# A change to a kernel

A Trainium2 kernel in raw Bass. Each change is traced through the code before it is run; then its result is given, and at the end why.

## The inputs

The reference program's inputs, by name, type and shape:

~~~text
x: float32 [2, 1024, 256]
ctx_1024: float32 [2, 154, 256]
fside_Bx16xSxS2_0: float32 [2, 16, 1024, 154]
mask_Bx16xSxS2_bk1: bool [2, 16, 1024, 154]
L0_attn_W_to: float32 [128, 256]
L0_attn_log_decay: float32 [64]
L0_attn_frequencies: float32 [64]
L0_attn_W_from: float32 [256, 128]
L0_attn_ln1_g: float32 [256]
L0_attn_ln1_b: float32 [256]
L0_attn_ln3_g: float32 [256]
L0_attn_ln3_b: float32 [256]
L0_attn_W_ffn1: float32 [1024, 256]
L0_attn_b_ffn1: float32 [1024]
L0_attn_W_ffn2: float32 [256, 1024]
L0_attn_b_ffn2: float32 [256]
L0_xattn_Wq: float32 [256, 256]
L0_xattn_bq: float32 [256]
L0_xattn_Wk: float32 [256, 256]
L0_xattn_bk: float32 [256]
L0_xattn_Wv: float32 [256, 256]
L0_xattn_bv: float32 [256]
L0_xattn_Wo: float32 [256, 256]
L0_xattn_bo: float32 [256]
L0_ffn_w1: float32 [1024, 256]
L0_ffn_conv_w: float32 [1024, 1, 3]
L0_ffn_conv_b: float32 [1024]
L0_ffn_w2: float32 [256, 1024]
L1_attn_Q: float32 [64, 256, 16]
L1_attn_K: float32 [64, 256, 16]
L1_attn_V: float32 [64, 256, 16]
L1_attn_W: float32 [256, 64, 16]
L1_xattn_q_weights: float32 [256, 16, 64]
L1_xattn_k_weights: float32 [256, 16, 64]
L1_xattn_v_weights: float32 [256, 16, 64]
L1_xattn_g_weights: float32 [256, 16, 64]
L1_xattn_g_bias: float32 [16, 64]
L1_xattn_o_weights: float32 [16, 64, 256]
L1_xattn_o_bias: float32 [256]
L1_ffn_w_gate: float32 [768, 256]
L1_ffn_w_up: float32 [768, 256]
L1_ffn_w_down: float32 [256, 768]
~~~

## The kernel

This version passes the check below. Parts that the changes do not touch are left out, as marked.

~~~python
from contextlib import ExitStack
import numpy as np
import concourse.bass as bass
from concourse import mybir
F32 = mybir.dt.float32
F32R = mybir.dt.float32r
BF16 = mybir.dt.bfloat16
U8 = mybir.dt.uint8
ALU = mybir.AluOpType
ACT = mybir.ActivationFunctionType
AX = mybir.AxisListType
P = 128
B, S, D = 2, 1024, 256
N = B * S
NT = N // P
BT = S // P
DC = D // P
S2 = 154
KT = S2 - P
H = 16
HP = H // 2
# ... lines 22 to 27 left out
NEG = -1.0e30
QMAX = 32767.0
LANES = 4
WIDE = 2
class Signals:
    def __init__(self, nc, ctx):
        self.nc, self.ctx, self.made = nc, ctx, {}
    def __call__(self, name):
        if name not in self.made:
            self.made[name] = self.ctx.enter_context(self.nc.semaphore(name.replace(".", "_")))
        return self.made[name]
class Waiter:
    def __init__(self, eng, signal):
        self.eng, self.sem, self.met = eng, signal, {}
    def wait_ge(self, name, value):
        if value > self.met.get(name, 0):
            self.met[name] = value
            self.eng.wait_ge(self.sem(name), value)
class Order:
    def __init__(self):
        self.steps, self.number, self.count = [], {}, {}
    def add(self, *steps):
        for step in steps:
            kind = step[0]
            self.count[kind] = self.count.get(kind, 0) + 1
            self.number[step] = self.count[kind]
            self.steps.append(step)
    def at(self, *step):
        return self.number[step]
    def meet(self):
        self.add(("meet", self.count.get("meet", 0)))
def together(*chains):
    chains = [iter(c) for c in chains]
    while chains:
        for c in list(chains):
            step = next(c, None)
            if step is None:
                chains.remove(c)
            else:
                yield step
def weave(first, second, lead=0, spare=0, heavy=1, cost=1.0):
    n, m = len(first), len(second)
    spent = lambda j: min(j, heavy) * cost + max(0, j - heavy)
    i = j = 0
    while i < n or j < m:
        if j >= m or (i < n and (i - lead) * spent(m) <= spent(j) * (n - spare - lead)):
            yield first[i]
            i += 1
        else:
            yield second[j]
            j += 1
class Kernel:
    pass
def rows(x, n=P):
# ... lines 82 to 87 stand in the diff
    yield ("stats", L, T)
    yield ("aggr", L, T)
    yield ("unit", L, T)
    if L < 7:
        yield ("turn", L, T)
        yield ("put", L, T)
    else:
        yield ("store", T)
def norm_vector(e, w, k):
    sem, at = k.sem, k.order.at
    def src(L, T):
        return k.xt(T) if L == 0 else k.r4[:, lane_of(L, T), :]
    def stats(L, T):
        if L:
            w.wait_ge("ln.r", at("r", L, T))
        e.bn_stats(k.st6[:, lane_of(L, T), :], src(L, T)).then_inc(sem("ln.stats"), 1)
    def aggr(L, T):
        w.wait_ge("ln.stats", at("stats", L, T))
        e.bn_aggr(k.mv[:, lane_of(L, T), :], k.st6[:, lane_of(L, T), :]).then_inc(sem("ln.aggr"), 1)
    def unit(L, T):
        lane = lane_of(L, T)
        w.wait_ge("ln.rstd", at("aggr", L, T))
        if L in (0, 1):
            w.wait_ge("ln.turn", k.turn_before.get((L, T), 0))
        if L == 7 and T >= LANES:
            w.wait_ge(f"store{lane}", 16 * (T // LANES))
        dst = k.xs4[:, lane, :] if L in (0, 1, 7) else k.xt(T)
        e.tensor_scalar(dst, src(L, T), k.mv[:, lane, 0:1], k.rstd[:, lane, 1:2], ALU.subtract, ALU.mult).then_inc(sem("ln.unit"), 1)
    return {"stats": stats, "aggr": aggr, "unit": unit}
def norm_pool(e, w, k):
    sem, at = k.sem, k.order.at
    def aggr(L, T):
        rs = k.rstd[:, lane_of(L, T), :]
        w.wait_ge("ln.aggr", at("aggr", L, T))
        e.tensor_scalar(rs[:, 0:1], k.mv[:, lane_of(L, T), 1:2], 1e-5, None, ALU.add).then_inc(sem("ln.eps"), 1)
        w.wait_ge("ln.eps", at("aggr", L, T))
        e.tensor_tensor(rs[:, 1:2], rs[:, 0:1], k.neghalf[:, :], ALU.pow).then_inc(sem("ln.rstd"), 1)
    return {"aggr": aggr}
def norm_tensor(e, w, k):
    sem, at = k.sem, k.order.at
# ... lines 128 to 151 stand in the diff
    sem = k.sem
    def flip(n):
        kind, srcs, dst, bank, by = k.flips[n]
        if kind == "spectral":
            w.wait_ge("ident", 1)
            w.wait_ge("load.spectral", 16 * 12)
        if kind == "ffn":
            w.wait_ge("load.ffn", 32)
        if kind == "context":
            w.wait_ge("load.context", 32)
        if kind == "x0":
            w.wait_ge("load.x0", 16 * 8)
            w.wait_ge("tails", 1)
        if kind == "w1i":
            w.wait_ge("identb", 1)
            w.wait_ge("tern.scalar", 5)
        if kind == "w2i":
            w.wait_ge("tern.scalar", 6)
        if kind == "qkv":
            w.wait_ge("load.causal", 16 * 4)
        if kind == "wz":
            w.wait_ge("wzp", 2)
        if kind in ("gate", "up", "down"):
# ... lines 175 to 192 stand in the diff
        if k.flips[n][4] != "scalar":
            return
        dst, src = flip_source(k, n)
        w.wait_ge("flip.turn", at("flip", n))
        e.copy(dst, src).then_inc(sem("flip.scalar"), 1)
    return {"flip": flip}
def flips_vector(e, w, k):
    sem, at = k.sem, k.order.at
    def flip(n):
        if k.flips[n][4] != "vector":
            return
        dst, src = flip_source(k, n)
        w.wait_ge("flip.turn", at("flip", n))
        e.tensor_copy(dst, src).then_inc(sem("flip.vector"), 1)
    return {"flip": flip}
def opening_tiles(k, sb, sc):
# ... lines 209 to 212 left out
    k.vr = sb("vr", [P, S], scope=sc)
    k.vi = sb("vi", [P, S], scope=sc)
# ... lines 215 to 223 left out
    k.ct = sb("ct", [P, B, D], scope=sc)
# ... lines 225 to 246 left out
def opening_sync(e, w, k):
    sem, a = k.sem, k.a
    def open_():
        e.dma_start(k.X[:, :].rearrange("p (t d) -> p t d", d=D), a["x"].rearrange("b (t p) d -> p (b t) d", p=P)).then_inc(sem("load.x"), 16)
# ... lines 251 to 255 left out
        e.dma_start(k.ct[0:KT, :, :], a["ctx_1024"][:, P:S2, :].rearrange("b k d -> k b d")).then_inc(sem("load.context"), 16)
# ... lines 257 to 262 left out
def opening_scalar(e, w, k):
    sem, a = k.sem, k.a
# ... lines 265 to 282 left out
    def spectrum(n):
        sl = slice(n * 512, (n + 1) * 512)
# ... lines 285 to 288 left out
def opening_vector(e, w, k):
    sem = k.sem
    def open_():
        w.wait_ge("ident", 1)
        e.tensor_copy(k.identb[:, :], k.ident[:, :]).then_inc(sem("identb"), 1)
# ... lines 294 to 312 left out
    def spectrum(n):
        sl = slice(n * 512, (n + 1) * 512)
# ... lines 315 to 321 left out
        for dst, col in ((first[:, :, 0], 8), (first[:, :, 3], 8), (second[:, :, 0], 12), (second[:, :, 3], 7)):
            e.tensor_scalar(dst, dst, k.par[:, col:col + 1], None, ALU.add)
    return {"open": open_, "spectrum": spectrum, "coefficients": coefficients}
def opening_pool(e, w, k):
    sem = k.sem
    def open_():
        e.memset(k.ident[:, :], 0.0).then_inc(sem("zeroed"), 1)
        w.wait_ge("zeroed", 1)
        e.affine_select(out=k.ident[:, :], in_=k.ident[:, :], compare_op=ALU.not_equal, fill=1.0,
                        base=0, pattern=[[-1, P]], channel_multiplier=1).then_inc(sem("ident"), 1)
# ... lines 332 to 336 left out
    sem = k.sem
# ... lines 338 to 345 left out
def recurrence_order(k):
# ... lines 347 to 386 left out
    for c in range(1, BT):
        rest = network_order(c - 1)
# ... lines 389 to 411 left out
def recurrence_vector(e, w, k):
    sem, at = k.sem, k.order.at
# ... lines 414 to 423 left out
    def rec(t):
# ... lines 425 to 428 left out
        d0 = bass.AP(k.sq, 6 * n + 5, [[2 * W6, P], [-1, 6]])
# ... lines 430 to 456 left out
    sem, at = k.sem, k.order.at
# ... lines 458 to 487 left out
    sem, at = k.sem, k.order.at
# ... lines 489 to 515 left out
    sem, at = k.sem, k.order.at
# ... lines 517 to 528 left out
class Cross:
    def __init__(self, name, L, dv, qscale):
        self.name, self.L, self.dv, self.qscale = name, L, dv, qscale
# ... lines 532 to 537 left out
    def blocks(self, hf):
# ... lines 539 to 541 left out
        self.kT = sb(nm + "kT", [P, B, 2, S2], scope=sc)
# ... lines 543 to 546 left out
        self.qT = sb(nm + "qT", [P, M, P], scope=sc)
        self.sS = sb(nm + "S", [P, H, S2], scope=sc)
        self.nm = sb(nm + "nm", [P, H], scope=sc)
        self.sm = sb(nm + "sm", [P, H], scope=sc)
        self.rl = sb(nm + "rl", [P, H], scope=sc)
# ... lines 552 to 559 left out
def cross_order(k, x):
# ... lines 561 to 568 left out
    def scores(g):
        groups = []
# ... lines 571 to 580 left out
        groups = [[(kd("turn"), g, n)] for n in range(5)]
# ... lines 582 to 591 left out
    for group in scores(0):
# ... lines 593 to 595 left out
        for group in weave(result(g), scores(g + 1) if g + 1 < NT else [], *((4, 2) if x.wide else (2, 2))):
# ... lines 597 to 607 left out
    sem, at, nm, PS = k.sem, k.order.at, x.name, k.PS
# ... lines 609 to 621 left out
        bank = 4 + 2 * ((p0 // 512 + b) % 2)
        w.wait_ge("cross.value.main", x.values + n - 1)
        w.wait_ge("cross.value.tail", x.values + n - 1)
        for tail in range(2):
# ... lines 626 to 643 left out
        e.matmul(PS[:, 1 + (i - 1) % 3, 0:wd * S2], x.qT[:, m, :], x.Kbd[g // BT][:, m, j * S2:(j + wd) * S2], start=True, stop=True).then_inc(sem(kd("score")), 1)
# ... lines 645 to 653 left out
        y.then_inc(sem(kd("turn")), 1)
# ... lines 655 to 680 left out
def cross_scalar(e, w, k, x):
    sem, at, nm, PS = k.sem, k.order.at, x.name, k.PS
    hp, M, dv = x.hp, x.M, x.dv
    kd = lambda kind: nm + "." + kind
    def key(b, m):
# ... lines 686 to 688 left out
        src = PS[:, 2 * b + m % 2, 0:S2]
# ... lines 690 to 693 left out
    def value(b, p0):
        if not x.wide:
            return
        bank = 4 + 2 * ((p0 // 512 + b) % 2)
# ... lines 698 to 707 left out
            e.mul(x.qT[:, ms[0]:ms[-1] + 1, :].rearrange("p m q -> p (m q)"), PS[:, 0, 0:len(ms) * P], x.qscale).then_inc(sem(kd("qT")), 1)
# ... lines 709 to 711 left out
        y.then_inc(sem(kd("qT")), 1)
    def score(g, n):
# ... lines 714 to 718 left out
        src = x.sS[:, h0:h0 + wd, :] if x.wide else PS[:, 1 + (i - 1) % 3, 0:wd * S2].rearrange("p (h q) -> p h q", h=wd)
        for h in range(wd):
            y = e.activation(x.sS[:, h0 + h, :], src[:, h, :], ACT.Exp, bias=x.nm[:, h0 + h:h0 + h + 1], accum_out=x.sm[:, h0 + h:h0 + h + 1])
        y.then_inc(sem(kd("exp")), 1)
    def turn(g, n):
# ... lines 724 to 734 left out
def cross_vector(e, w, k, x):
    sem, at, nm, PS = k.sem, k.order.at, x.name, k.PS
    hp, M, dv = x.hp, x.M, x.dv
    kd = lambda kind: nm + "." + kind
    def setup():
        e.tensor_reduce(x.hm[:, :], k.ident[:, :].rearrange("p (h q) -> p h q", h=hp), AX.X, ALU.add).then_inc(sem("cross.hm"), 1)
# ... lines 741 to 746 left out
    def value(b, p0):
        wd = min(512, H * dv)
        bank = 4 + 2 * ((p0 // 512 + b) % 2)
# ... lines 750 to 752 left out
        for j in range(hp):
            dst = x.Vm[b][:, h0 + j:h0 + nh:hp, j * dv:(j + 1) * dv]
            src = PS[:, bank, 0:wd].rearrange("p (m j v) -> p m j v", j=hp, v=dv)[:, :, j, :]
# ... lines 756 to 761 left out
        if not x.wide:
            for h in range(h0, h0 + nh):
                j = h % 4
                dst = x.Vt[b][32 * j:32 * j + KT, h // 4, (h % hp) * dv:(h % hp + 1) * dv]
                y = e.tensor_tensor(dst, PS[0:KT, bank + 1, h * dv - p0:(h + 1) * dv - p0], k.x0bv[0:KT, h * dv:(h + 1) * dv], ALU.add)
            y.then_inc(sem("cross.value.tail"), 1)
    def score(g, n):
        m, j, wd = x.pieces[n]
        i, h0 = at(kd("score"), g, n), m * hp + j
        src = PS[:, 1 + (i - 1) % 3, 0:wd * S2]
# ... lines 772 to 783 left out
    def normal(g, hh):
# ... lines 785 to 792 left out
        y.then_inc(sem(kd("rl")), 1)
    def turn(g, n):
# ... lines 795 to 797 left out
    def mix(g, hf):
        ms = x.blocks(hf)
        wd = len(ms) * P
        dst = x.yT[:, ms[0]:ms[-1] + 1, :].rearrange("p m q -> p (m q)")
# ... lines 802 to 813 left out
def cross_pool(e, w, k, x):
    sem, at, nm = k.sem, k.order.at, x.name
    kd = lambda kind: nm + "." + kind
    def setup():
        e.memset(x.Pt[:, :, :], 0.0)
        for b in range(B):
            e.memset(x.Vm[b][:, :, :], 0.0).then_inc(sem("cross.zero"), 1)
            e.memset(x.Vt[b][:, :, :], 0.0).then_inc(sem("cross.zero"), 1)
    def normal(g, hh):
# ... lines 823 to 828 left out
        e.tensor_tensor(x.Pt[:, h0:h0 + 8, 0:KT], x.sS[:, h0:h0 + 8, P:S2], over(KT), ALU.mult).then_inc(sem(kd("normal")), 1)
# ... lines 830 to 837 left out
def cross1_sync(e, w, k, x):
    sem, a, at = k.sem, k.a, k.order.at
    def setup():
        for n in "qkvg":
            e.dma_start(k.x1w[n][:, :, :], a[f"L1_xattn_{n}_weights"].rearrange("(c p) h e -> p c (h e)", p=P)).then_inc(sem("load.x1"), 16)
        e.dma_start(k.x1o[:, :, :], a["L1_xattn_o_weights"].rearrange("(m j) v o -> (j v) m o", j=2)).then_inc(sem("load.x1"), 16)
# ... lines 844 to 851 left out
def cross1_scalar(e, w, k):
    sem, a = k.sem, k.a
    def setup():
        e.dma_start(k.x1gb[:, :], a["L1_xattn_g_bias"].rearrange("(m j) v -> (j v) m", j=2)).then_inc(sem("load.x1"), 16)
        e.dma_start(k.x1bo[:, :], rows(a["L1_xattn_o_bias"])).then_inc(sem("load.x1"), 16)
# ... lines 857 to 865 left out
    k.cv = sb("cv", [P, 4, 512], scope=sc)
# ... lines 867 to 870 left out
def ternary_order(k):
    o = k.order
    def first(T):
        for kind in ("t1.absmax", "t1.floor", "t1.steps", "t1.inverse", "t1.scale", "t1.round", "t1.turn", "t1.spread"):
# ... lines 875 to 880 left out
    def lane(b, part, ln):
# ... lines 882 to 887 left out
    for T in range(0, NT, WIDE):
# ... lines 889 to 895 left out
def ternary_vector(e, w, k):
    sem, at = k.sem, k.order.at
# ... lines 898 to 900 left out
        ln = T % 2
# ... lines 902 to 906 left out
    def steps(T, n, wcol):
# ... lines 908 to 932 left out
        b, t, ln = T // BT, T % BT, T % 2
# ... lines 934 to 952 left out
        ln = T % 2
# ... lines 954 to 969 left out
def ternary_tensor(e, w, k):
    sem, at, PS = k.sem, k.order.at, k.PS
    def turn1(T):
        ln = T % 2
# ... lines 974 to 982 left out
    def mm1(T, hf):
        ln = T % 2
        w.wait_ge("t1.xiT", at("t1.turn", T))
# ... lines 986 to 991 left out
    def turn2(T):
        ln, q = T % 2, T % 4
        part = T % BT // 4
        w.wait_ge("t2.silu", at("t2.conv3", T // BT, part, EC - 1))
        if at("t2.turn", T) > 2:
            w.wait_ge("t.absmax", NT + at("t2.turn", T) - 2)
        for j in range(EC):
            m = e.transpose(PS[:, 2 * ln + j // 4, (j % 4) * P:(j % 4 + 1) * P], k.hs[:, part, j, q * P:(q + 1) * P], k.ident[:, :])
        m.then_inc(sem("t2.turn"), 1)
    def mm2(T):
        ln = T % 2
# ... lines 1003 to 1010 left out
def ternary_scalar(e, w, k):
    sem, at, a = k.sem, k.order.at, k.a
# ... lines 1013 to 1015 left out
    def turn1(T):
        ln = T % 2
        w.wait_ge("t1.turn", at("t1.turn", T))
        if T >= 2:
            w.wait_ge("t1.mm", at("t1.mm", T - 2, 1))
        e.copy(k.xiT[:, ln, :, :].rearrange("p c q -> p (c q)"), k.PS[:, 4 + ln, 0:P].bitcast(BF16)).then_inc(sem("t1.xiT"), 1)
    def spread1(T):
# ... lines 1023 to 1025 left out
        e.copy(k.rsb[:, T % 2, :], k.PS[:, 6 + T % 2, 0:P]).then_inc(sem("t.rsb"), 1)
    def spread2(T):
        w.wait_ge("t.spread", NT + at("t2.spread", T))
        w.wait_ge("t2.scale", at("t2.spread", T) - 2)
        e.copy(k.rsb[:, T % 2, :], k.PS[:, 4 + T % 2, 0:P]).then_inc(sem("t.rsb"), 1)
    def conv0(b, part, j):
        w.wait_ge("load.taps", 32)
        w.wait_ge("t2.silu", at("t2.conv0", b, part, j) - 4)
        e.activation(k.cv[:, j % 4, :], k.hb[:, j, b, part * 512 + 1:part * 512 + 513], ACT.Identity, scale=k.cw[:, j, 1:2], bias=k.cw[:, j, 3:4]).then_inc(sem("t2.conv"), 1)
    def conv3(b, part, j):
        w.wait_ge("t2.conv2", at("t2.conv2", b, part, j))
        if b:
            w.wait_ge("t2.scale", at("t2.scale", (b - 1) * BT + part * 4 + 3))
        e.activation(k.hs[:, part, j, :], k.cv[:, j % 4, :], ACT.Silu).then_inc(sem("t2.silu"), 1)
    return {"taps": taps, "t1.turn": turn1, "t1.spread": spread1, "t2.spread": spread2, "t2.conv0": conv0, "t2.conv3": conv3}
def ternary_pool(e, w, k):
    def taps():
        e.memset(k.hb[:, :, :, 0:S + 2:S + 1], 0.0)
    return {"taps": taps}
def causal_tiles(k, sb, sc, inner):
    with ExitStack() as lo:
        k.YT = sb("YT", [P, HP, S], scope=sc)
        k.WzT = sb("WzT", [P, HP, D], scope=sc)
        k.wqkv = [sb(f"w{n}T", [P, DC, H * 64], scope=inner) for n in "qkv"]
# ... lines 1050 to 1065 stand in the diff
    n = 0
    for m in range(3):
        v = k.raw[m][:, :].rearrange("q (d h) -> q h d", h=H)
        for c in range(DC):
# ... lines 1070 to 1344 stand in the diff
        for n in range(3):
            e.dma_start(k.raw[n][:, :], a["L1_attn_" + "QKV"[n]].rearrange("q d h -> q (d h)")).then_inc(sem("load.causal"), 16)
        e.dma_start(k.wz[:, :, :], a["L1_attn_W"].rearrange("(c p) v h -> p c (v h)", p=P)).then_inc(sem("load.causal"), 16)
    return {"causal_load": load}
def swiglu_tiles(k, sb, sc):
# ... lines 1350 to 1363 left out
    k.oq = sb("oq", [P, LANES, IC, P], scope=sc)
def swiglu_order(k):
    o = k.order
    o.add(("f.load",))
    for n, nm in enumerate(k.fraw):
        o.add(("f.weight", n))
        n0 = len(k.flips)
        if nm == "down":
            u = k.fraw[nm][:, :].rearrange("p (c d) -> p c d", c=DC)
            for i, m in enumerate(range(0, IC, 2)):
# ... lines 1374 to 1398 left out
def swiglu_sync(e, w, k):
    sem, a, at = k.sem, k.a, k.order.at
# ... lines 1401 to 1404 left out
    def store(T):
        w.wait_ge("ln.unit", at("unit", 7, T))
        e.dma_start(k.out.rearrange("b s d -> (b s) d")[T * P:(T + 1) * P, :], k.xs4[:, lane_of(7, T), :]).then_inc(sem(f"store{T % LANES}"), 16)
    def end():
        for lane in range(LANES):
            w.wait_ge(f"store{lane}", 16 * NT // LANES)
    return {"f.load": load, "store": store, "end": end}
def swiglu_vector(e, w, k):
    sem, at, PS = k.sem, k.order.at, k.PS
    bl = IC * D // 32
    def blk(x, i):
# ... lines 1416 to 1495 left out
    sem, at, PS = k.sem, k.order.at, k.PS
# ... lines 1497 to 1509 left out
        ln = T % LANES
# ... lines 1511 to 1518 left out
    sem, at, PS = k.sem, k.order.at, k.PS
# ... lines 1520 to 1528 left out
def walk(e, w, k, steps):
    for step in k.order.steps:
        kind, key = step[0], step[1:]
        if kind == "meet":
            e.drain().then_inc(k.sem("meet"), 1)
            w.wait_ge("meet", 5 * (key[0] + 1))
        elif kind in steps:
# ... lines 1536 to 1559 left out
def build(nc, a, out):
    ctx = ExitStack()
    with ctx:
        ctx.enter_context(nc.allow_non_contiguous_dma(reason="small vectors, read as columns"))
        k = Kernel()
        k.a, k.out, k.sem, k.order = a, out, Signals(nc, ctx), Order()
        k.flips = []
        def sb(name, shape, dt=F32, scope=None):
            return (scope or ctx).enter_context(nc.sbuf_tensor(name, shape, dt))
        k.PS = ctx.enter_context(nc.psum_tensor("PS", [P, 8, 512], F32))
        k.X = sb("X", [P, NT * D])
        k.XT = sb("XT", [P, DC, N])
        k.ident = sb("ident", [P, P])
        k.ones = sb("ones", [P, P])
        k.neghalf = sb("neghalf", [P, 1])
        k.r4 = sb("r4", [P, LANES, D])
# ... lines 1576 to 1581 left out
        k.identb = sb("identb", [P, P], BF16)
        k.xt = lambda T: k.X[:, T * D:(T + 1) * D]
# ... lines 1584 to 1589 left out
        k.w1i = sb("w1i", [P, DC, EC * P], BF16, scope=early)
        k.w2i = sb("w2i", [P, EC, D], BF16, scope=early)
# ... lines 1592 to 1607 left out
        with ExitStack() as sc:
            ternary_tiles(k, sb, sc)
        ternary_order(k)
        early.close()
        with ExitStack() as sc:
# ... lines 1613 to 1619 stand in the diff
        k.x1.loaded = 16 * 7
        k.x1.WQ = lambda c, m: k.x1w["q"][:, c, m * P:(m + 1) * P]
        k.x1.WK = lambda c, m: k.x1w["k"][:, c, m * P:(m + 1) * P]
        k.x1.WV = lambda c, p0, wd: k.x1w["v"][:, c, p0:p0 + wd]
# ... lines 1624 to 1630 left out
        k.turn_before, held = {}, {}
        for step in k.order.steps:
            if step[0] == "turn":
                lane = lane_of(step[1], step[2])
                k.turn_before[step[1:]] = held.get(lane, 0)
                held[lane] = k.order.at(*step)
        k.flip_free, count, held = {}, {"scalar": 0, "vector": 0}, {}
        for step in k.order.steps:
            if step[0] == "flip":
                bank, by = k.flips[step[1]][3:5]
                k.flip_free[step[1]] = {"scalar": 0, "vector": 0, **held.get(bank, {})}
                count[by] += 1
                held[bank] = {by: count[by]}
# ... lines 1644 to 1669 left out
~~~

## The check

Each version is built for the chip and then run in the instruction-level simulator with its race detector on. The run must end, and the outputs must be finite and agree with the reference within bounds. A version can fail by a data race, a semaphore race, a deadlock, NaN or inf, wrong values, a read of memory that it has not written, or a refusal by the build. The simulator fills memory that was never written with NaN and refuses most reads of bytes that still belong to an earlier tile.

## Change 1, to the kernel above

~~~diff
--- before.py
+++ after.py
@@ -82,6 +82,8 @@
     return bass.AP(x.tensor, x.offset, [[0, n], [1, x.shape[-1]]])
 def lane_of(L, T):
     return {0: T % LANES, 1: T // BT, 2: T // BT, 3: 0, 4: T % WIDE, 5: T % LANES, 6: 0, 7: T % LANES}[L]
+def turn_place(L, T):
+    return (7, D) if L == 5 and T < BT else (7 - lane_of(L, T), 0)
 def norm_chain(L, T):
     if L:
         yield ("r", L, T)
@@ -128,24 +130,28 @@
     def turn(L, T):
         lane = lane_of(L, T)
         w.wait_ge("ln.unit", at("unit", L, T))
-        w.wait_ge("ln.put", k.turn_before.get((L, T), 0))
+        bank, col = turn_place(L, T)
+        if bank == 7 and L == 5 and T < BT:
+            w.wait_ge(*k.before7[("turn", L, T)])
+        else:
+            w.wait_ge("ln.put", k.turn_before.get((L, T), 0))
         src = k.xs4[:, lane, :] if L in (0, 1) else k.xt(T)
         for c in range(DC):
-            m = e.transpose(k.PS[:, 7 - lane, c * P:(c + 1) * P], src[:, c * P:(c + 1) * P], k.ident[:, :])
+            m = e.transpose(k.PS[:, bank, col + c * P:col + (c + 1) * P], src[:, c * P:(c + 1) * P], k.ident[:, :])
         m.then_inc(sem("ln.turn"), 1)
     return {"turn": turn}
 def norm_scalar(e, w, k):
     sem, at = k.sem, k.order.at
     def put(L, T):
-        lane = lane_of(L, T)
+        bank, col = turn_place(L, T)
         w.wait_ge("ln.turn", at("turn", L, T))
         if L in (0, 1):
             g = 4 * L
             for c in range(DC):
-                m = e.activation(k.XT[:, c, T * P:(T + 1) * P], k.PS[:, 7 - lane, c * P:(c + 1) * P], ACT.Identity,
+                m = e.activation(k.XT[:, c, T * P:(T + 1) * P], k.PS[:, bank, c * P:(c + 1) * P], ACT.Identity,
                                  scale=k.lnc[:, g + c:g + c + 1], bias=k.lnc[:, g + 2 + c:g + 3 + c])
         else:
-            m = e.copy(k.XT[:, :, T * P:(T + 1) * P], k.PS[:, 7 - lane, 0:D].rearrange("p (c q) -> p c q", c=DC))
+            m = e.copy(k.XT[:, :, T * P:(T + 1) * P], k.PS[:, bank, col:col + D].rearrange("p (c q) -> p c q", c=DC))
         m.then_inc(sem("ln.put"), 1)
     return {"put": put}
 def flips_tensor(e, w, k):
@@ -175,18 +181,19 @@
             w.wait_ge("fw.done", 1 + ("gate", "up", "down").index(kind))
         for name in ("scalar", "vector"):
             w.wait_ge("flip." + name, k.flip_free[n][name])
-        dt = srcs[0].dtype
-        idn = k.ident if dt == F32 else k.identb
-        ps = k.PS[:, bank, :] if dt == F32 else k.PS[:, bank, :].bitcast(BF16)
-        rows_, width = srcs[0].shape[0], int(np.prod(srcs[0].shape[1:]))
+        ps, rows_, width = flip_space(k, n)
+        idn = k.identb if kind in ("w1i", "w2i") else k.ident
         for q, x in enumerate(srcs):
             m = e.transpose(ps[0:width, q * rows_:(q + 1) * rows_], x, idn[0:rows_, 0:rows_])
         m.then_inc(sem("flip.turn"), 1)
     return {"flip": flip}
+def flip_space(k, n):
+    kind, srcs, dst, bank, by = k.flips[n]
+    return k.PS[:, bank, :] if srcs[0].dtype == F32 else k.PS[:, bank, :].bitcast(BF16), srcs[0].shape[0], srcs[0].shape[1]
 def flip_source(k, n):
     kind, srcs, dst, bank, by = k.flips[n]
-    ps = k.PS[:, bank, :] if srcs[0].dtype == F32 else k.PS[:, bank, :].bitcast(BF16)
-    return dst, ps[0:int(np.prod(srcs[0].shape[1:])), 0:len(srcs) * srcs[0].shape[0]]
+    ps, rows_, width = flip_space(k, n)
+    return dst, ps[0:width, 0:len(srcs) * rows_]
 def flips_scalar(e, w, k):
     sem, at = k.sem, k.order.at
     def flip(n):
@@ -1050,16 +1057,15 @@
         k.raw = [sb(f"w{n}raw", [64, D * H], scope=lo) for n in "qkv"]
         k.wz = sb("wz", [P, DC, 64 * H], scope=lo)
         k.wzp = sb("wzp", [P, DC, 64 * H], scope=lo)
-    k.qhi, k.q2, k.khl, k.k2 = [[sb(f"{name}{s}", [P, 2, S], F32R, scope=inner) for s in range(2)] for name in ("qhi", "q2", "khl", "k2")]
+    k.qT = [sb(f"qT{s}", [P, S], scope=inner) for s in range(2)]
+    k.kT = [sb(f"kT{s}", [P, S], scope=inner) for s in range(2)]
     k.V = [sb(f"V{s}", [P, BT, P], scope=inner) for s in range(2)]
-    k.vT = sb("vT", [P, S], scope=inner)
-    k.nmx = sb("nmx", [P, 2, BT, 2], scope=inner)
-    k.nm16 = sb("nm16", [P, 2, BT], scope=inner)
-    k.mq = sb("mq", [P, P], BF16, scope=inner)
-    k.mkq = sb("mkq", [P, P], BF16, scope=inner)
-    k.px = sb("px", [P, 6, 512], scope=inner)
-    k.sp_ = sb("sp_", [P, 2, 2, 512], scope=inner)
-    k.rc = sb("rc", [P, 512], scope=inner)
+    k.px = [sb(f"px{s}", [P, 2, S], scope=inner) for s in range(2)]
+    k.pT = [sb(f"pT{s}", [P, 2 * BT, P], scope=inner) for s in range(2)]
+    k.cmask = sb("cmask", [P, P], BF16, scope=inner)
+    k.cnm = sb("cnm", [P, 4, 2], scope=inner)
+    k.cl = sb("cl", [P, 4, 2], scope=inner)
+    k.crl = sb("crl", [P, 4, 2], scope=inner)
 def causal_order(k):
     o = k.order
     n0 = len(k.flips)
@@ -1070,275 +1076,218 @@
             for hf in range(2):
                 k.flip_of("qkv", [v[:, hf * 8 + q, c * P:(c + 1) * P] for q in range(8)], k.wqkv[m][:, c, hf * 512:(hf + 1) * 512], n % 4, ("vector", "scalar")[n % 2])
                 n += 1
-    n1 = len(k.flips)
     for n, p in enumerate(range(0, HP, 2)):
         k.flip_of("wz", [k.wzp[:, c, q * P:(q + 1) * P] for q in (p, p + 1) for c in range(DC)],
                   k.WzT[:, p:p + 2, :].rearrange("p q d -> p (q d)"), 4 + n % 2, ("vector", "scalar")[n % 2])
-    o.add(("causal_load",))
-    o.add(*[("flip", n) for n in range(n0, n1)])
-    o.add(("wzp",))
-    o.add(*[("flip", n) for n in range(n1, len(k.flips))])
-    o.meet()
+    o.add(("causal_load",), ("wzp",))
+    o.add(*[("flip", n) for n in range(n0, len(k.flips))])
     o.add(("causal_setup",))
     o.meet()
     def prepare(u):
-        groups = [[("proj", u, m, blk)] for m, blk in ((0, 0), (1, 0), (2, 0), (0, 1), (1, 1), (2, 1))]
-        groups += [[("vturn", u, hf)] for hf in range(2)]
-        for h in range(2):
-            groups += [[("top", u, h, qt, part)] for qt in range(BT) for part in range(1 + (qt >= 4))]
-            groups.append([("tops", u, h)])
+        return [[("cq", u, 0)], [("ck", u, 0)], [("cv", u, 0)], [("cq", u, 1)], [("ck", u, 1)], [("cv", u, 1)]]
+    def tail(b):
+        groups = []
+        for T in range(b * BT, (b + 1) * BT):
+            chain = list(norm_chain(5, T))
+            groups.append([("zout", T), *chain[:3]])
+            groups.append(chain[3:])
         return groups
-    def attend(u):
-        groups = []
-        waiting = []
-        for qb in range(2):
-            for j in range(4 * qb + 4):
-                group = [("sc", u, qb, j)]
-                if waiting:
-                    group.append(("sum", *waiting[-1]))
-                waiting.append((u, qb, j))
-                if len(waiting) > 2:
-                    group.append(("pv", *waiting.pop(0)))
-                groups.append(group)
-            groups.append([("sum", *waiting[-1])] + [("pv", *x) for x in waiting] + [("total", u, qb)])
-            waiting = []
-        return groups
+    units = [(u, qt) for u in range(2 * HP) for qt in range(BT)]
     for group in prepare(0):
         o.add(*group)
-    for u in range(2 * HP):
-        later = []
-        for group in weave(attend(u), prepare(u + 1) if u + 1 < 2 * HP else [], 1, 3, 8, 2.5):
-            if group[-1][0] == "total":
-                o.add(*group, *later)
-                later = [("invert", u, group[-1][2], c) for c in range(4)]
-            else:
-                o.add(*group)
-                if later:
-                    o.add(later.pop(0))
-        o.add(*later)
-        if u % HP == HP - 1:
-            b = u // HP
-            o.meet()
-            for t0 in range(0, BT, LANES):
-                Ts = [b * BT + t0 + ln for ln in range(LANES)]
-                o.add(*together(*[[("zout", T), *norm_chain(5, T)] for T in Ts]))
-            o.meet()
-    k.use67 = {}
-    used = [0, 0]
+    for n, (u, qt) in enumerate(units):
+        if qt == 0:
+            rest = prepare(u + 1) if u + 1 < len(units) // BT else []
+            if u == HP + 1:
+                rest = tail(0) + rest
+            total = len(rest)
+        o.add(("cs", u, qt))
+        if n >= 2:
+            o.add(("cp", *units[n - 2]))
+        for _ in range(-(-total * (qt + 1) // BT) - (total - len(rest))):
+            o.add(*rest.pop(0))
+        if n >= 1:
+            o.add(("ct", *units[n - 1]))
+        o.add(("cn", u, qt))
+    o.add(("ct", *units[-1]), ("cp", *units[-2]), ("cp", *units[-1]))
+    o.meet()
+    for t0 in range(BT, NT, LANES):
+        o.add(*together(*[[("zout", T), *norm_chain(5, T)] for T in range(t0, t0 + LANES)]))
+    o.meet()
+    k.before7, before = {}, None
     for step in o.steps:
-        if step[0] in ("proj", "vturn", "top", "tops"):
-            j = sum(used) % 2
-            used[j] += 1
-            k.use67[step] = (6 + j, used[j])
+        mine = {"cq": "c.q", "ck": "c.k", "cv": "c.v"}.get(step[0])
+        value = o.at(*step)
+        if step[0] == "zout" and step[1] < BT:
+            mine, value = "ln.r", o.at("r", 5, step[1])
+        if step[0] == "turn" and step[1] == 5 and step[2] < BT:
+            mine, value = "ln.put", o.at("put", 5, step[2])
+        if mine:
+            k.before7[step] = before or (mine, 0)
+            before = (mine, value)
+def causal_bank(qt, h):
+    return 2 * h + (qt % 2 if qt < 4 else 0)
+def causal_groups(qt):
+    blocks = [(h, j) for h in range(2) for j in range(qt + 1)]
+    return [blocks[i:i + 4] for i in range(0, len(blocks), 4)]
 def causal_tensor(e, w, k):
     sem, at, PS = k.sem, k.order.at, k.PS
-    def turn_n(u, qb, j):
-        return at("sc", u, qb, j) - 1
-    def own_bank(step):
-        bank, n = k.use67[step]
-        w.wait_ge(f"bank{bank}.free", n - 1)
-        return bank
-    def done(step):
-        bank, n = k.use67[step]
-        w.wait_ge(f"bank{bank}.free", n)
-    def proj(u, m, blk):
+    def cq(u, blk):
         b, pair = u // HP, u % HP
-        bank = own_bank(("proj", u, m, blk))
+        w.wait_ge(*k.before7[("cq", u, blk)])
         for c in range(DC):
-            y = e.matmul(PS[:, bank, :], k.wqkv[m][:, c, pair * P:(pair + 1) * P], k.XT[:, c, b * S + blk * 512:b * S + (blk + 1) * 512], start=c == 0, stop=c == DC - 1)
-        y.then_inc(sem("c.proj"), 1)
-    def vturn(u, hf):
-        bank = own_bank(("vturn", u, hf))
-        done(("proj", u, 2, hf))
+            y = e.matmul(PS[:, 7, :], k.wqkv[0][:, c, pair * P:(pair + 1) * P], k.XT[:, c, b * S + blk * 512:b * S + (blk + 1) * 512], start=c == 0, stop=c == DC - 1)
+        y.then_inc(sem("c.qmm"), 1)
+    def ck(u, blk):
+        b, pair = u // HP, u % HP
+        w.wait_ge(*k.before7[("ck", u, blk)])
+        for c in range(DC):
+            y = e.matmul(PS[:, 7, :], k.wqkv[1][:, c, pair * P:(pair + 1) * P], k.XT[:, c, b * S + blk * 512:b * S + (blk + 1) * 512], start=c == 0, stop=c == DC - 1)
+        y.then_inc(sem("c.kmm"), 1)
+    def cv(u, hf):
+        b, pair = u // HP, u % HP
+        w.wait_ge(*k.before7[("cv", u, hf)])
         for q in range(4):
-            y = e.transpose(PS[:, bank, q * P:(q + 1) * P], k.vT[:, (hf * 4 + q) * P:(hf * 4 + q + 1) * P], k.ident[:, :])
-        y.then_inc(sem("c.vturn"), 1)
-    def top(u, h, qt, part):
-        s = u % 2
-        bank = own_bank(("top", u, h, qt, part))
-        done(("proj", u, 0, qt // 4))
-        done(("proj", u, 1, part))
-        k0, k1 = part * 512, min((qt + 1) * P, part * 512 + 512)
-        diag = k1 == (qt + 1) * P
-        y = e.matmul(PS[:, bank, 0:k1 - k0], k.qhi[s][:, h, qt * P:(qt + 1) * P], k.khl[s][:, h, k0:k1], start=True, stop=not diag, skip_group_check=True)
-        if diag:
-            y = e.matmul(PS[:, bank, k1 - k0 - P:k1 - k0], k.identb[:, :], k.mq[:, :], start=False, stop=True, skip_group_check=True)
-        y.then_inc(sem("c.top"), 1)
-    def tops(u, h):
-        bank = own_bank(("tops", u, h))
-        w.wait_ge("c.nm16", at("tops", u, h))
-        e.transpose(PS[0:BT, bank, 0:P], k.nm16[:, h, :], k.ident[:, :]).then_inc(sem("c.tops"), 1)
-    def sc(u, qb, j):
-        s, n = u % 2, turn_n(u, qb, j)
-        c0 = max(0, (j - 4 * qb) * P)
-        q0, q1 = qb * 512 + c0, (qb + 1) * 512
-        diag = j >= 4 * qb
-        for hf in range(2):
-            done(("tops", u, hf))
-            done(("vturn", u, hf))
+            t0 = b * S + (hf * 4 + q) * P
+            for c in range(DC):
+                y = e.matmul(PS[:, 7, q * P:(q + 1) * P], k.XT[:, c, t0:t0 + P], k.wqkv[2][:, c, pair * P:(pair + 1) * P], start=c == 0, stop=c == DC - 1)
+        y.then_inc(sem("c.vmm"), 1)
+    def cs(u, qt):
+        s, n = u % 2, at("cs", u, qt) - 1
+        width = (qt + 1) * P
+        w.wait_ge("c.q", at("cq", u, qt // 4))
+        w.wait_ge("c.k", at("ck", u, qt // 4))
+        clear = n - 2 if 1 <= qt < 4 else n - 1
         for h in range(2):
-            bank = 2 * (n % 2) + h
-            w.wait_ge("c.exp", 2 * (n - 2) + h + 1)
-            e.matmul(PS[:, bank, c0:512], k.khl[s][:, h, j * P:(j + 1) * P], k.qhi[s][:, h, q0:q1], start=True, stop=False, skip_group_check=True)
-            y = e.matmul(PS[:, bank, c0:512], k.k2[s][:, h, j * P:(j + 1) * P], k.q2[s][:, h, q0:q1], start=False, stop=not diag, skip_group_check=True)
-            if diag:
-                y = e.matmul(PS[:, bank, c0:c0 + P], k.identb[:, :], k.mkq[:, :], start=False, stop=True, skip_group_check=True)
-            y.then_inc(sem("c.score"), 1)
-    def pv(u, qb, j):
-        s, n = u % 2, turn_n(u, qb, j)
-        c0 = max(0, (j - 4 * qb) * P)
-        w.wait_ge("c.exp", 2 * n + 2)
-        w.wait_ge("c.y", 2 * u + qb)
+            w.wait_ge("c.exp", 2 * clear + h + 1)
+        for k0 in range(0, width, 512):
+            k1 = min(width, k0 + 512)
+            for h in range(2):
+                rows_ = slice(h * 64, (h + 1) * 64)
+                e.matmul(PS[:, causal_bank(qt, h) + k0 // 512, 0:k1 - k0], k.qT[s][rows_, qt * P:(qt + 1) * P], k.kT[s][rows_, k0:k1],
+                         start=True, stop=k1 < width, skip_group_check=True)
+        d0 = (width - P) % 512
         for h in range(2):
-            y = e.matmul(PS[h * 64:(h + 1) * 64, 4, c0:512], k.V[s][:, j, h * 64:(h + 1) * 64], k.px[:, 2 * (n % 3) + h, c0:512],
-                         start=j == 0, stop=j == 4 * qb + 3, skip_group_check=True)
+            e.matmul(PS[:, causal_bank(qt, h) + (width - P) // 512, d0:d0 + P], k.identb[:, :], k.cmask[:, :],
+                     start=False, stop=True, skip_group_check=True).then_inc(sem("c.score"), 1)
+    def ct(u, qt):
+        ring = (at("cs", u, qt) - 1) % 2
+        w.wait_ge("c.normal", at("cn", u, qt))
+        for i, group in enumerate(causal_groups(qt)):
+            bank, n = k.tbank[u, qt, i]
+            w.wait_ge(f"c.pT{bank}", n - 1)
+            for q, (h, j) in enumerate(group):
+                y = e.transpose(PS[:, bank, q * P:(q + 1) * P], k.px[ring][:, h, j * P:(j + 1) * P], k.ident[:, :])
+            y.then_inc(sem(f"c.turn{bank}"), 1)
+    def cp(u, qt):
+        s, ring = u % 2, (at("cs", u, qt) - 1) % 2
+        for i in range(len(causal_groups(qt))):
+            bank, n = k.tbank[u, qt, i]
+            w.wait_ge(f"c.pT{bank}", n)
+        w.wait_ge("c.v", at("cv", u, qt // 4))
+        if qt % 4 == 0:
+            w.wait_ge("c.y", 2 * u + qt // 4)
+        for j in range(qt + 1):
+            for h in range(2):
+                y = e.matmul(PS[h * 64:(h + 1) * 64, 6, qt % 4 * P:(qt % 4 + 1) * P], k.V[s][:, j, h * 64:(h + 1) * 64], k.pT[ring][:, h * (qt + 1) + j, :],
+                             start=j == 0, stop=j == qt, skip_group_check=True)
         y.then_inc(sem("c.pv"), 1)
-    def total(u, qb):
-        w.wait_ge("c.sum.pool", at("sum", u, qb, 4 * qb + 3))
-        w.wait_ge("c.sum.vector", at("sum", u, qb, 4 * qb + 3))
-        w.wait_ge("c.invert", 4 * (2 * u + qb))
-        for h in range(2):
-            y = e.matmul(PS[h * 64:(h + 1) * 64, 5, :], k.ones[:, 0:64], k.sp_[:, qb, h, :], start=True, stop=True)
-        y.then_inc(sem("c.total"), 1)
     def zout(T):
         t, ln = T % BT, T % LANES
-        if t >= LANES:
+        w.wait_ge("c.y", 2 * (T // BT + 1) * HP)
+        bank = ln
+        if T < BT:
+            bank = 7
+            w.wait_ge(*k.before7[("zout", T)])
+        elif t >= LANES:
             w.wait_ge("ln.r", at("r", 5, T - LANES))
         for p in range(HP):
-            y = e.matmul(PS[:, ln, 0:D], k.YT[:, p, t * P:(t + 1) * P], k.WzT[:, p, :], start=p == 0, stop=p == HP - 1)
+            y = e.matmul(PS[:, bank, 0:D], k.YT[:, p, t * P:(t + 1) * P], k.WzT[:, p, :], start=p == 0, stop=p == HP - 1)
         y.then_inc(sem("c.zout"), 1)
-    return {"proj": proj, "vturn": vturn, "top": top, "tops": tops, "sc": sc, "pv": pv, "total": total, "zout": zout}
+    return {"cq": cq, "ck": ck, "cv": cv, "cs": cs, "ct": ct, "cp": cp, "zout": zout}
 def causal_scalar(e, w, k):
     sem, at, PS = k.sem, k.order.at, k.PS
-    def proj(u, m, blk):
-        s = u % 2
-        bank, n = k.use67[("proj", u, m, blk)]
-        sl = slice(blk * 512, (blk + 1) * 512)
-        w.wait_ge("c.proj", at("proj", u, m, blk))
-        if m == 2:
-            e.copy(k.vT[:, sl], PS[:, bank, :]).then_inc(sem(f"bank{bank}.free"), 1)
-            return
+    def cq(u, blk):
+        w.wait_ge("c.qmm", at("cq", u, blk))
+        e.mul(k.qT[u % 2][:, blk * 512:(blk + 1) * 512], PS[:, 7, :], 1.0 / 256).then_inc(sem("c.q"), 1)
+    def cs(u, qt):
+        n = at("cs", u, qt) - 1
+        width = (qt + 1) * P
         for h in range(2):
-            src = PS[h * 64:h * 64 + 64, bank, :]
-            if m == 0:
-                e.copy(k.qhi[s][0:64, h, sl], src)
-                e.copy(k.qhi[s][64:128, h, sl], src).then_inc(sem("c.high"), 1)
-            else:
-                e.copy(k.khl[s][0:64, h, sl], src)
-                e.copy(k.k2[s][0:64, h, sl], src).then_inc(sem("c.high"), 1)
-    def vturn(u, hf):
-        bank, n = k.use67[("vturn", u, hf)]
-        w.wait_ge("c.vturn", at("vturn", u, hf))
-        e.copy(k.V[u % 2][:, hf * 4:hf * 4 + 4, :].rearrange("p j v -> p (j v)"), PS[:, bank, :]).then_inc(sem(f"bank{bank}.free"), 1)
-    def sc(u, qb, j):
-        n = at("sc", u, qb, j) - 1
-        c0 = max(0, (j - 4 * qb) * P)
-        order = [st for st in k.turns[max(0, n - 3):n]]
-        for h in range(2):
-            w.wait_ge("c.score", 2 * n + h + 1)
-            w.wait_ge("c.pv", n - 2)
-            name = "c.sum." + ("pool", "vector")[h]
-            if n >= 3:
-                w.wait_ge(name, at("sum", *order[0]))
-                if order[1][2] == 1:
-                    w.wait_ge(name, at("sum", *order[1]))
-            e.activation(k.px[:, 2 * (n % 3) + h, c0:512], PS[:, 2 * (n % 2) + h, c0:512], ACT.Exp, scale=1.0 / 256).then_inc(sem("c.exp"), 1)
-    def total(u, qb):
-        w.wait_ge("c.pv", at("pv", u, qb, 4 * qb + 3))
-        e.copy(k.YT[:, u % HP, qb * 512:(qb + 1) * 512], PS[:, 4, :]).then_inc(sem("c.y"), 1)
-    return {"proj": proj, "vturn": vturn, "sc": sc, "total": total}
-def causal_add(e, w, k, h, name):
-    sem, at = k.sem, k.order.at
-    def add(u, qb, j):
-        n = at("sc", u, qb, j) - 1
-        c0 = max(0, (j - 4 * qb) * P)
-        slot, before = 2 * (n % 3) + h, 2 * ((n - 1) % 3) + h
-        dst, src, one = k.sp_[:, qb, h, c0:512], k.px[:, slot, c0:512], k.px[:, before, c0:512]
-        w.wait_ge("c.exp", 2 * n + h + 1)
-        i = at("sum", u, qb, j)
-        if j == 0 and qb == 0:
-            w.wait_ge("c.total", 2 * u)
-            e.tensor_copy(k.sp_[:, 0, h, 0:P], k.px[:, slot, 0:P]).then_inc(sem(name), 1)
-        elif j == 0:
-            e.sem_inc(sem(name), 1)
-        elif j == 1:
-            w.wait_ge("c.total", 2 * u + qb - 1)
-            e.tensor_tensor(dst, one, src, ALU.add).then_inc(sem(name), 1)
-        else:
-            w.wait_ge(name, i - 1)
-            e.tensor_tensor(dst, dst, src, ALU.add).then_inc(sem(name), 1)
-    return add
+            bank = causal_bank(qt, h)
+            src = PS[:, bank:bank + 2, :].rearrange("p b q -> p (b q)")[:, 0:width] if width > 512 else PS[:, bank, 0:width]
+            w.wait_ge("c.max", 2 * n + h + 1)
+            if n >= 2:
+                pu, pqt = divmod(n - 2, BT)
+                for i in range(len(causal_groups(pqt))):
+                    tb, m = k.tbank[pu, pqt, i]
+                    w.wait_ge(f"c.turn{tb}", m)
+                w.wait_ge("c.normal", n - 1)
+            e.activation(k.px[n % 2][:, h, 0:width], src, ACT.Exp, bias=k.cnm[:, n % 4, h:h + 1], accum_out=k.cl[:, n % 4, h:h + 1]).then_inc(sem("c.exp"), 1)
+    def ct(u, qt):
+        ring = (at("cs", u, qt) - 1) % 2
+        for i, group in enumerate(causal_groups(qt)):
+            bank, n = k.tbank[u, qt, i]
+            if bank == 5:
+                w.wait_ge("c.turn5", n)
+                e.copy(k.pT[ring][:, 4 * i:4 * i + len(group), :].rearrange("p b q -> p (b q)"), PS[:, 5, 0:len(group) * P]).then_inc(sem("c.pT5"), 1)
+    def cp(u, qt):
+        if qt % 4 == 3:
+            w.wait_ge("c.pv", at("cp", u, qt))
+            e.copy(k.YT[:, u % HP, (qt - 3) * P:(qt + 1) * P], PS[:, 6, :]).then_inc(sem("c.y"), 1)
+    return {"cq": cq, "cs": cs, "ct": ct, "cp": cp}
 def causal_vector(e, w, k):
     sem, at, PS = k.sem, k.order.at, k.PS
     def wzp():
         w.wait_ge("load.causal", 16 * 4)
         for c in range(DC):
             e.tensor_copy(k.wzp[:, c, :].rearrange("p (h v) -> p h v", h=H), k.wz[:, c, :].rearrange("p (v h) -> p h v", h=H)).then_inc(sem("wzp"), 1)
-    def setup():
-        for s in range(2):
-            e.memset(k.q2[s][64:P, :, :].bitcast(F32), 0.0)
-            e.memset(k.k2[s][64:P, :, :].bitcast(F32), 1.0)
-    def proj(u, m, blk):
-        if m == 2:
-            return
-        s = u % 2
-        bank, n = k.use67[("proj", u, m, blk)]
-        sl = slice(blk * 512, (blk + 1) * 512)
-        i = 8 * u + 4 * blk + 2 * m
+    def ck(u, blk):
+        w.wait_ge("c.kmm", at("ck", u, blk))
+        e.tensor_copy(k.kT[u % 2][:, blk * 512:(blk + 1) * 512], PS[:, 7, :]).then_inc(sem("c.k"), 1)
+    def cv(u, hf):
+        w.wait_ge("c.vmm", at("cv", u, hf))
+        e.tensor_copy(k.V[u % 2][:, hf * 4:hf * 4 + 4, :].rearrange("p j v -> p (j v)"), PS[:, 7, :]).then_inc(sem("c.v"), 1)
+    def cs(u, qt):
+        n = at("cs", u, qt) - 1
+        width = (qt + 1) * P
         for h in range(2):
-            src = PS[h * 64:h * 64 + 64, bank, :]
-            w.wait_ge("c.high", i + h + 1)
-            if m == 0:
-                y = e.tensor_tensor(k.q2[s][0:64, h, sl], src, k.qhi[s][h * 64:h * 64 + 64, h, sl].bitcast(F32), ALU.subtract)
-            else:
-                y = e.tensor_tensor(k.khl[s][64:P, h, sl], src, k.khl[s][0:64, h, sl].bitcast(F32), ALU.subtract)
-        y.then_inc(sem(f"bank{bank}.free"), 1)
-    def top(u, h, qt, part):
-        bank, n = k.use67[("top", u, h, qt, part)]
-        k0, k1 = part * 512, min((qt + 1) * P, part * 512 + 512)
-        w.wait_ge("c.top", at("top", u, h, qt, part))
-        e.tensor_reduce(k.nmx[:, h, qt, part:part + 1], PS[:, bank, 0:k1 - k0], AX.X, ALU.max, negate=True).then_inc(sem(f"bank{bank}.free"), 1)
-    def tops(u, h):
-        s = u % 2
-        for part in range(2):
-            bank, n = k.use67[("top", u, h, BT - 1, part)]
-            w.wait_ge(f"bank{bank}.free", n)
-        e.tensor_reduce(k.nm16[:, h, :], k.nmx[:, h, :, :], AX.X, ALU.min).then_inc(sem("c.nm16"), 1)
-        bank, n = k.use67[("tops", u, h)]
-        w.wait_ge("c.tops", at("tops", u, h))
-        e.tensor_tensor(k.q2[s][64:64 + BT, h, :].rearrange("p (t q) -> p t q", q=P),
-                        bass.AP(PS, bank * 512, [[8 * 512, BT], [0, BT], [1, P]]), bass.AP(k.ident, 0, [[P, BT], [1, BT], [0, P]]), ALU.mult).then_inc(sem(f"bank{bank}.free"), 1)
-    def invert(u, qb, c):
-        i = at("total", u, qb)
-        w.wait_ge("c.total", i)
-        if c == 0:
-            w.wait_ge("c.ymul", i - 1)
-        e.reciprocal(k.rc[:, c * P:(c + 1) * P], PS[:, 5, c * P:(c + 1) * P]).then_inc(sem("c.invert"), 1)
+            bank = causal_bank(qt, h)
+            src = PS[:, bank:bank + 2, :].rearrange("p b q -> p (b q)")[:, 0:width] if width > 512 else PS[:, bank, 0:width]
+            w.wait_ge("c.score", 2 * n + h + 1)
+            w.wait_ge("c.exp", 2 * (n - 4) + h + 1)
+            e.tensor_reduce(k.cnm[:, n % 4, h:h + 1], src, AX.X, ALU.max, negate=True).then_inc(sem("c.max"), 1)
+    def ct(u, qt):
+        ring = (at("cs", u, qt) - 1) % 2
+        for i, group in enumerate(causal_groups(qt)):
+            bank, n = k.tbank[u, qt, i]
+            if bank == 4:
+                w.wait_ge("c.turn4", n)
+                e.tensor_copy(k.pT[ring][:, 4 * i:4 * i + len(group), :].rearrange("p b q -> p (b q)"), PS[:, 4, 0:len(group) * P]).then_inc(sem("c.pT4"), 1)
+    def cn(u, qt):
+        n = at("cs", u, qt) - 1
+        w.wait_ge("c.exp", 2 * n + 2)
+        w.wait_ge("c.normal", n - 3)
+        e.reciprocal(k.crl[:, n % 4, :], k.cl[:, n % 4, :]).then_inc(sem("c.rl"), 1)
     def r(L, T):
         ln = T % LANES
         w.wait_ge("c.zout", at("zout", T))
-        e.scalar_tensor_tensor(k.r4[:, ln, :], PS[:, ln, 0:D], 1.0 / 16, k.xt(T), ALU.mult, ALU.add).then_inc(sem("ln.r"), 1)
-    return {"wzp": wzp, "causal_setup": setup, "proj": proj, "top": top, "tops": tops, "invert": invert,
-            "sum": causal_add(e, w, k, 1, "c.sum.vector"), "r5": r}
+        e.scalar_tensor_tensor(k.r4[:, ln, :], PS[:, 7 if T < BT else ln, 0:D], 1.0 / 16, k.xt(T), ALU.mult, ALU.add).then_inc(sem("ln.r"), 1)
+    return {"wzp": wzp, "ck": ck, "cv": cv, "cs": cs, "ct": ct, "cn": cn, "r5": r}
 def causal_pool(e, w, k):
     sem, at = k.sem, k.order.at
     def setup():
-        e.memset(k.mq[:, :], 0.0).then_inc(sem("zeroed"), 1)
+        e.memset(k.cmask[:, :], 0.0).then_inc(sem("zeroed"), 1)
         w.wait_ge("zeroed", 2)
-        e.affine_select(out=k.mq[:, :], in_=k.mq[:, :], compare_op=ALU.is_ge, fill=NEG, base=0, pattern=[[-1, P]], channel_multiplier=1)
-        e.memset(k.mkq[:, :], 0.0).then_inc(sem("zeroed"), 1)
-        w.wait_ge("zeroed", 3)
-        e.affine_select(out=k.mkq[:, :], in_=k.mkq[:, :], compare_op=ALU.is_ge, fill=NEG, base=0, pattern=[[1, P]], channel_multiplier=-1)
-        e.memset(k.nmx[:, :, :, :], 3.0e38)
-    def invert(u, qb, c):
-        if c < 3:
-            return
-        i = at("total", u, qb)
-        y = k.YT[:, u % HP, qb * 512:(qb + 1) * 512]
-        w.wait_ge("c.invert", 4 * i)
-        w.wait_ge("c.y", i)
-        e.tensor_tensor(y, y, k.rc[:, :], ALU.mult).then_inc(sem("c.ymul"), 1)
-    return {"causal_setup": setup, "invert": invert, "sum": causal_add(e, w, k, 0, "c.sum.pool")}
+        e.affine_select(out=k.cmask[:, :], in_=k.cmask[:, :], compare_op=ALU.is_ge, fill=NEG, base=0, pattern=[[-1, P]], channel_multiplier=1)
+    def cn(u, qt):
+        n = at("cs", u, qt) - 1
+        width = (qt + 1) * P
+        w.wait_ge("c.rl", n + 1)
+        for h in range(2):
+            y = e.tensor_scalar(k.px[n % 2][:, h, 0:width], k.px[n % 2][:, h, 0:width], k.crl[:, n % 4, h:h + 1], None, ALU.mult)
+        y.then_inc(sem("c.normal"), 1)
+    return {"causal_setup": setup, "cn": cn}
 def causal_sync(e, w, k):
     sem, a = k.sem, k.a
     def load():
@@ -1613,7 +1562,13 @@
             with ExitStack() as inner:
                 causal_tiles(k, sb, sc, inner)
         causal_order(k)
-        k.turns = [step[1:] for step in k.order.steps if step[0] == "sc"]
+        k.tbank, used = {}, [0, 0]
+        for step in k.order.steps:
+            if step[0] == "ct":
+                for i in range(len(causal_groups(step[2]))):
+                    j = sum(used) % 2
+                    used[j] += 1
+                    k.tbank[step[1], step[2], i] = (4 + j, used[j])
         with ExitStack() as sc:
             cross1_weights(k, sb, sc)
             k.x1.tiles(sb, sc)
~~~

### Trace

1. Hunks in order.
- `turn_place`: layer 5 with T<8 transposes into bank 7, columns 256..511; every other case keeps `7 - lane`.
- `turn`/`put`: use that place; the wait becomes `k.before7`.
- Flips: `flip_space`, with `width` = `shape[1]`; the identity is picked by kind.
- `causal_tiles`: `qT`, `kT`, `px`, `pT`, `cmask`, `cnm`, `cl`, `crl` replace the split operands.
- `causal_order`: `wzp` before the flips; `cq`/`ck`/`cv`/`cs`/`cp`/`ct`/`cn` steps; a woven `tail(0)`; the `before7` chain.
- Tensor, scalar, vector and pool handlers: scores in banks 0-3, turns in 4 and 5, PV in 6, projections in 7.
- `build`: `k.tbank` replaces `k.turns`.

2. Flips. Is `shape[1]` the same as the old product? For the qkv source `v[:, hf * 8 + q, c * P:(c + 1) * P]` the shape is [64,128], and for wz it is [128,128]; both give 128. Some other sources are in left-out lines, so nothing is concluded about them. `wzp` now comes first: vector waits only `load.causal` 64 and raises `wzp` to 2 before its own flips. No cycle there.

3. Space. `qhi`, `q2`, `khl`, `k2` took 8 x 8 KiB. The new `qT` and `kT` take 16 KiB, `px` 16 KiB, `pT` 16 KiB, while the old `px`, `sp_`, `vT` and `rc` leave. The total shrinks.

4. Score banks. Can `cs` overwrite scores still being read? qt=0 uses banks 0 and 2, qt=1 banks 1 and 3, qt=4..7 all four. `clear = n - 2 if 1 <= qt < 4 else n - 1`. At n=1 the other parity is free. At n=4 the waits reach `c.exp` 2*3+2=8, so unit 3 is finished. At n=8 (qt=0 after qt=7) they reach 16. At n=9, clear=7 also gives 16, covering the last user of banks 1 and 3. The exp waits for `c.max`, so the vector read is over too. The heads' K=64 matmuls go to different banks, and the mask matmul adds after a start in its own bank. Width 1024: the mask goes to bank offset 1, column 384. Closed.

5. `px` and the statistics. Exp n writes `px[n % 2]`; it waits for the turns of n-2 and `c.normal` n-1, which is unit n-2. `cnm[n % 4]` waits for the exp of n-4 with the same h. `crl` waits `c.normal` n-3, hence unit n-4. `cl` is read before the normalisation of n-2, so its four slots are covered. Pool's in-place multiply waits `c.rl` n+1, itself after `c.exp` 2n+2, and no pool operand is in PSUM. Closed.

6. `pT` and banks 4-6. `ct` for unit n-1 sits after `cp` for n-3 on TensorE; the Trainium skill's TensorE page says matmuls start and complete in program order, so the copy after `c.turn` cannot overtake that reader. Each turn waits the previous copy of its own bank. `cp` at qt 0 or 4 waits `c.y` 2u or 2u+1, protecting bank 6. Each 128-column accumulation finishes before the next starts, so clearing the bits (Trainium skill, PSUM page) destroys no open sum; the two heads write different quadrants.

7. Double-buffered projections. During u, `cq(u+1,0)` comes at qt=0, `ck` at 1, `cv` at 2 (at u=9, behind `tail(0)`, they come later). `cp(u-1,7)`, the last reader of the same V buffer, is emitted at qt=1, ahead of `cv`. `cs(u-1,7)` also precedes the new q and k. These hold.

8. Bank 7. Every user waits the evacuation of its predecessor: `c.q`, `c.k`, `c.v`, `ln.r`, `ln.put`. `zout(0)` waits the last `c.v`; its turn waits `ln.r`; `zout(1)` waits `ln.put`. The chain is serial, and each evacuator stands before the next user in the order. No bank conflict or cycle is found.

9. YT lifetime. Who holds its bytes when `tail(0)` reads? `k.YT = sb("YT", [P, HP, S], scope=sc)` has eight pair slots and no batch dimension. The writer is `e.copy(k.YT[:, u % HP, (qt - 3) * P:(qt + 1) * P], PS[:, 6, :])`. Batch 0 is u=0..7, and after u=7 `c.y` is 16. The old code met and ran all zouts of the batch at `u % HP == HP - 1`, before the next unit; that separation is gone. The new condition is `if u == HP + 1: rest = tail(0) + rest`, so zout starts at u=9. In between comes u=8, with 8 % 8 = 0: `cp(8,3)` is emitted at (8,5) and overwrites YT[:,0,0:512] with batch 1, pair 0, as `c.y` 17. `cp(8,7)` overwrites YT[:,0,512:1024] as `c.y` 18.

10. Which does the zout see, and is it ordered? The wait in `zout` is 2*(0+1)*8 = 16, which does not exclude 17. At u=9, total = 16+6 = 22; qt=0 pops 3 groups, so `zout(0)` stands after `cp(8,6)`. TensorE's `cp(8,4)` has already waited `c.y` 17. So zout(0) surely reads the batch 1 values in slot 0, without a race. zout(1) to zout(3) do too. zout(4) is group index 8, popped at qt=2 after `cp(9,0)`, which waited `c.y` 18; zout(4) to zout(7) read the second overwritten half, ordered again.

11. Do slots 1..7 race? `cp(9,3)` is emitted at (9,5) and writes YT[:,1,0:512]; zout(0..3) are issued by qt=2 and precede it on TensorE, and the copy waits `c.pv`. zout(7), group 14, is popped at qt=5, before `cp(9,7)` at u=10. Those slots still hold batch 0. One of eight head pairs is wrong for all 1024 rows of batch 0.

12. The rest of the tail. `put` rewrites XT columns of batch 0, whose last projection reader was u=7. `r4` is reused by vector only behind `c.zout`, which TensorE raises after the turns that waited the earlier `ln.unit`. Batch 1's tail follows a meet and has right YT data.

13. Forecast: the memory accesses traced are ordered and finite, but batch 0's output projection adds p=0 from the wrong batch on every schedule. The residual and layer norm carry finite, wrong values to the output. No refusal or race found above comes first. The small remaining doubt is whether the bounds tolerate one mixed-up pair of heads.

Verdict before the run: it gives wrong values (chance of passing: 4 in 100).

### Result

The version failed with a data race.

~~~text
RaceCondition: Single-core race (core 0)
WRITE(wzp) without proper synchronization with prior op WRITE(cmask) which is Pool instruction #292, but this WRITE is only synchronized with Pool instructions through #290.
Prior Instruction I-22704 :  PL TensorScalarAffineSelect out=[dt.bfloat16@cmask_set:[[128, 128], [1, 128]]] in=[R[Pool_val_-246811958_22705], dt.bfloat16@cmask_set:[[128, 128], [1, 128]]] base=0 pattern=[[-1, 128]] channel_multiplier=1 compare_op=AluOpType.is_ge fill_value=nan 
Current Instruction I-19076 : DVE TensorCopy wait:S[load_causal]>=64 out=[dt.float32@wzp_set:[[2048, 128], [1, 1024]]] in=[dt.float32@wz_set:[[2048, 128], [1, 16], [16, 64]]]  update:S[wzp]++1
~~~

## Trying a fix

Vector #I-19076, the `wzp` copy, writes bytes that Pool #292's affine_select on `cmask` has written, while the copy's ordering reaches Pool only through #290. `wzp` belongs to scope `lo`; `cmask` is allocated after `lo` closes, over its bytes. Change 1 deleted the `o.meet()` between the flips and `causal_setup`, so Pool, with no work there, runs setup while vector waits for `load.causal`. Restoring the meet orders all reads and writes of `lo` before setup; one wait on `wzp` would leave the flips' reads uncovered.

The same slip, reuse before the last use, hits YT as step 9 found: u=8 refills slot 0 before `tail(0)` reads it. Nine slots, indexed by unit modulo `HP + 1`, keep batch 0 intact and the woven tail.

~~~diff
--- before.py
+++ after.py
@@ -1052,5 +1052,5 @@
 def causal_tiles(k, sb, sc, inner):
     with ExitStack() as lo:
-        k.YT = sb("YT", [P, HP, S], scope=sc)
+        k.YT = sb("YT", [P, HP + 1, S], scope=sc)
         k.WzT = sb("WzT", [P, HP, D], scope=sc)
         k.wqkv = [sb(f"w{n}T", [P, DC, H * 64], scope=inner) for n in "qkv"]
@@ -1082,4 +1082,5 @@
     o.add(("causal_load",), ("wzp",))
     o.add(*[("flip", n) for n in range(n0, len(k.flips))])
+    o.meet()
     o.add(("causal_setup",))
     o.meet()
@@ -1203,5 +1204,5 @@
             w.wait_ge("ln.r", at("r", 5, T - LANES))
         for p in range(HP):
-            y = e.matmul(PS[:, bank, 0:D], k.YT[:, p, t * P:(t + 1) * P], k.WzT[:, p, :], start=p == 0, stop=p == HP - 1)
+            y = e.matmul(PS[:, bank, 0:D], k.YT[:, (T // BT * HP + p) % (HP + 1), t * P:(t + 1) * P], k.WzT[:, p, :], start=p == 0, stop=p == HP - 1)
         y.then_inc(sem("c.zout"), 1)
     return {"cq": cq, "ck": ck, "cv": cv, "cs": cs, "ct": ct, "cp": cp, "zout": zout}
@@ -1235,5 +1236,5 @@
         if qt % 4 == 3:
             w.wait_ge("c.pv", at("cp", u, qt))
-            e.copy(k.YT[:, u % HP, (qt - 3) * P:(qt + 1) * P], PS[:, 6, :]).then_inc(sem("c.y"), 1)
+            e.copy(k.YT[:, u % (HP + 1), (qt - 3) * P:(qt + 1) * P], PS[:, 6, :]).then_inc(sem("c.y"), 1)
     return {"cq": cq, "cs": cs, "ct": ct, "cp": cp}
 def causal_vector(e, w, k):
~~~

The meet puts setup after every engine's work on the raw weights. In YT, u=8 takes slot 8 and u=9 takes slot 0: `cp(9,3)` follows zout(0..3), and `cp(9,7)` follows zout(7), so each overwrite comes after its readers. Batch 1 then reads slots 8, 0..6. YT grows by 4 KiB, less than the removed split operands freed. The remaining risk is a further fault in the new attention chain or in left-out lines. Chance of passing: 84 in 100.

The patched version passed the check.

The pass confirms that the restored meet removes the race, and outputs stayed within bounds with nine YT slots; the patched version was not run on a chip. The patch cures the fault. No run tested the YT lines alone. Pool's mask setup no longer overlaps the loads and flips, and YT takes 4 KiB more. Allocating `cmask` beside `wqkv`, before the tiles of `lo`, would also separate it from `wzp`.

## Why change 1 failed

Separate engines need a semaphore around shared bytes, as the Trainium skill's architecture page says. Before the change the meet ahead of `causal_setup` supplied it; the one left comes after the clobbering. YT's second fault has its own rule: a write ordered ahead of the readers of the old value gives wrong values without a race. A chip would be harmed: the mask could be overwritten with weights, or `wzp` with mask values.

The trace in hindsight. Step 1 left the removed `o.meet()` out of its list, and step 2, besides the flip widths, looked only at `wzp` moving ahead of the flips, closing with "No cycle there." Step 3 added sizes ("The total shrinks") without asking whose bytes the new tiles take. No step visited `setup` on Pool. The printed `with ExitStack() as lo:` followed by `scope=inner` tiles, beside `o.add(("causal_setup",))` with no meet before it, showed the hazard. In the kernel before the change that meet protected reuse of the same bytes, there against DVE's memsets of `k2` if the space is filled in order. Step 13's "No refusal or race found above comes first" rested on this gap.

Steps 9 to 11 hold on recount: `zout(0)` follows `cp(8,4)`, which waited `c.y` 17, so slot 0 already holds batch 1. This second fault was never run alone, since the race stopped the check and the patched version mends both.

To carry over. When a change removes or moves an all-engine meet, list each engine's writes, up to the next meet, that fall on bytes of a scope already closed. For each, find an ordering after the old tile's last reads and writes on every engine, the writing one included, or keep the new tile off those bytes.
